# A change to a kernel

A Trainium2 kernel in raw Bass. Each change is traced through the code before it is run; then its result is given, and at the end why.

## The kernel

This version passes the check below. Parts that the changes do not touch are left out, as marked.

~~~python
from contextlib import ExitStack
import concourse.bass as bass
from concourse import mybir
ALU = mybir.AluOpType
ACT = mybir.ActivationFunctionType
AX_X = mybir.AxisListType.X
F32 = mybir.dt.float32
F32R = mybir.dt.float32r
I32 = mybir.dt.int32
P = 128
EPS = 1e-5
def gated_attention_and_experts(nc, x, ctx_in, g_xattn, g_ffn, ln1_g, ln1_b, ln2_g, ln2_b,
                                wq, wk, wv, wfc, wg, ws1, ws3, ws2, we1, we3, we2, out, w_dram):
    B, L, D = x.shape
    E, _, F = we1.shape
    HEADS = 16
    HD = D // HEADS
    SCALE = float(HD) ** -0.5
    NT = B * L // P
    HG = HEADS // 2
    CG = HG * HD
    NE = E + 1
    FH = F // P
    CH = 4
    NC = NT // CH
    CT = CH * P
    UP = 2 * F
    EW = UP + FH * D
    WALL = NE * EW
    WSL = 2 * P
    SPLITS = WALL // WSL
    WS_FROM = NT - 1 - SPLITS
    T = B * L
# ... lines 34 to 48 stand in the diff
    assert B % 2 == 0 and L == 64 and D == P and WALL % WSL == 0 and 0 < WS_FROM < 6 and T % ROWS == 0 and NT == 32
# ... lines 50 to 63 stand in the diff
        xT_hi = sb("xT_hi", [P, NC, CT], F32R)
        xT_lo = sb("xT_lo", [P, NC, CT], F32R)
        wq_sb = sb("wq_sb", [P, D])
        wk_sb = sb("wk_sb", [P, D])
# ... lines 68 to 74 left out
        ident = sb("ident", [P, P])
        head_ab = sb("head_ab", [P, 2, HG])
        head_mask = sb("head_mask", [P, HG])
        stats = sb("stats", [P, 2, 6])
        mv = sb("mv", [P, 2, 2, 2])
# ... lines 80 to 82 left out
        rstd_b = sb("rstd_b", [P, 2, 2])
        scale_in = sb("scale_in", [P, 2, 2])
        minus_half = sb("minus_half", [P, 2])
        eps = sb("eps", [P, 2])
        norm = sb("norm", [P, 2, 2, D])
# ... lines 88 to 100 left out
        mv2 = sb("mv2", [P, 2, 2])
        xT_f32 = sb("xT_f32", [P, 2, D])
        order = sb("order", [P, E])
        top1 = sb("top1", [P, NT])
# ... lines 105 to 111 stand in the diff
        place = sb("place", [P, E * GT])
        carry = sb("carry", [P, NG + 1, E])
# ... lines 114 to 147 stand in the diff
        p_x2_turn = ps[:, 6, 0:D]
        p_x2_late = ps[:, 7, 0:D]
        p_q = ps[:, 1, 0:P]
        p_v = ps[:, 1, 256:256 + 2 * CG].rearrange("p (a h d) -> p a h d", a=2, d=HD)
# ... lines 152 to 157 left out
        p_totals = ps[:, 7, 2 * D + 64:2 * D + 64 + E]
        p_logit = ps[:, 7, 2 * D:2 * D + NT * E].rearrange("p (t e) -> p t e", e=E)
        x_in = [sem(f"x_in{i}") for i in range(4)]
        c_in = [sem(f"c_in{i}") for i in range(4)]
# ... lines 162 to 203 left out
        xn2_turned = sem("xn2_turned")
        xT_lo_ready = sem("xT_lo_ready")
        w_hi_ready = sem("w_hi_ready")
        w_split = sem("w_split")
        logits_ready = sem("logits_ready")
        gate_exp = sem("gate_exp")
        route = sem("route")
        g_ready = sem("g_ready")
# ... lines 212 to 218 stand in the diff
        rows_zero = sem("rows_zero")
        tables_ready = sem("tables_ready")
        table_step = sem("table_step")
# ... lines 222 to 225 left out
        slots_ready = sem("slots_ready")
        scattered = sem("scattered")
        wbuf_in = [sem(f"wbuf{i}_in") for i in range(WBUF)]
        xrows_in = [sem(f"xrows{i}_in") for i in range(XBUF)]
        rows_turned = sem("rows_turned")
        rows_hi = sem("rows_hi")
        rows_lo = sem("rows_lo")
        low_done = sem("low_done")
        yT_ready = sem("yT_ready")
# ... lines 235 to 240 stand in the diff
        block = stack.enter_context(nc.Block())
        FIRST, LAST = -3, NT + 5
# ... lines 243 to 253 left out
        def within(i):
            return not isinstance(i, int) or 0 <= i < NT
        def reused(i, n=2):
# ... lines 257 to 266 stand in the diff
        def w_down(n, low, f):
# ... lines 268 to 274 stand in the diff
        def splits(t):
            return not isinstance(t, int) or WS_FROM <= t < WS_FROM + SPLITS
# ... lines 277 to 295 stand in the diff
                    sp.wait_ge(w_in, 64)
            blocks = xs.rearrange("(n p r) d -> n p (r d)", p=P, r=ZROWS)
            def load_slice(j):
                if j >= RING:
                    sp.wait_ge(w_split, j - RING + 1)
                e, part = divmod(j, 3)
                if part < 2:
                    src = ((we1, we3)[part][e] if e < E else (ws1, ws3)[part])
                    to = w_raw[:, j % RING, :]
                else:
                    src = (we2[e] if e < E else ws2).rearrange("(h f) d -> f h d", f=P)
# ... lines 307 to 351 stand in the diff
                sp.dma_start(ot[:, o, :], x_sb[:, o, :]).then_inc(out_done, 16)
            sp.wait_ge(out_done, 16 * NC)
        @block.gpsimd
        def _(pool):
            pool.memset(ident[:, :], 0.0).then_inc(ident_zero, 1)
# ... lines 357 to 364 left out
            pool.affine_select(out=head_ab[:, :, :], in_=head_ab[:, :, :], compare_op=ALU.is_ge, fill=0.0,
                               base=HD - 1, pattern=[[CG, 2], [HD, HG]], channel_multiplier=-1).then_inc(mask_step, 1)
            pool.wait_ge(mask_step, 3)
            pool.tensor_tensor(head_mask[:, :], head_ab[:, 0, :], head_ab[:, 1, :], ALU.add).then_inc(mask_ready, 1)
            pool.wait_ge(mask_ready, 1)
            pool.iota(order[:, :], [[-1, E]], base=E, channel_multiplier=0,
                      allow_small_or_imprecise_dtypes=True).then_inc(consts_ready, 1)
            pool.memset(minus_half[:, :], -0.5)
            pool.memset(eps[:, :], EPS).then_inc(scale_step, 1)
# ... lines 374 to 387 stand in the diff
                                   pattern=[[1, E], [-1, E]], channel_multiplier=0)
                for n, t in begins.items():
# ... lines 390 to 398 stand in the diff
                    pool.wait_ge(rows_zero, 16 * (XALL // (P * ZROWS)))
                for k in range(2):
                    pool.indirect_dma_start(out=xs, out_offset=bass.IndirectOffsetOnAxis(pos[:, k, i:i + 1], 0),
                                            in_=c_sb[:, i, :], in_offset=None).then_inc(scattered, 16)
            def variance_late(i, b):
                pool.wait_ge(aggr2_done, i + 1)
                pool.tensor_tensor(var_b_eps[:, 1:2], mv2[:, b, 1:2], eps[:, 0:1], ALU.add).then_inc(var2_done, 1)
# ... lines 406 to 411 left out
            def step(t, b):
# ... lines 413 to 460 left out
                if splits(t):
                    pool.wait_ge(w_hi_ready, t - WS_FROM + 1)
                    s = w_slice(t)
                    pool.tensor_tensor(w_lo[:, s], w_raw[:, (t - WS_FROM) % RING, :], w_hi[:, s].bitcast(F32),
                                       ALU.subtract).then_inc(w_split, 1)
                i = t - 3
                if isinstance(t, int) and t >= NT and within(i):
                    variance_late(i, m)
# ... lines 469 to 504 stand in the diff
                act.dma_start(t[:, :], src).then_inc(w_in, 16)
            for k, src in enumerate((ln1_g, ln1_b, ln2_g, ln2_b)):
# ... lines 507 to 512 left out
            def gate_exponentials(g):
                t0, t1 = GROUPS[g]
                if g > 0:
                    act.wait_ge(pos_ready, g)
                act.wait_ge(logits_ready, t1)
                act.activation(by_tile(gate_tmp[:, 0, 0:(t1 - t0) * E]), p_logit[:, t0:t1, :], ACT.Exp,
                               scale=-1.0).then_inc(gate_exp, 1)
# ... lines 520 to 587 left out
            def silu(n):
                for f in range(FH):
                    act.wait_ge(g_ready, n * FH + f + 1)
                    if n > 0:
                        act.wait_ge(h_done, (n - 1) * FH + f + 1)
                    else:
                        act.wait_ge(o_ready, NT)
                    act.activation(act_g[:, f, :], ps[:, up_bank(f, 0), :], ACT.Silu).then_inc(silu_done, 1)
            def high(n):
                for f in range(FH):
                    act.wait_ge(h_done, n * FH + f + 1)
                    if n >= 2:
# ... lines 600 to 607 stand in the diff
                if n >= 2:
                    act.wait_ge(y_turned, n - 1)
                act.activation(yT[:, n % 2, :], ps[:, 4 + n % 2, :], ACT.Copy).then_inc(yT_ready, 1)
            def unit(n):
# ... lines 612 to 626 stand in the diff
            dve.wait_ge(v_static, 1)
# ... lines 628 to 630 left out
            def then(instruction):
                count[0] += 1
                instruction.then_inc(route, 1)
                dve.wait_ge(route, count[0])
            def routing(g, part):
# ... lines 636 to 649 left out
                if part == 0:
                    if g == 0:
                        then(dve.tensor_scalar(gate3[:, :], gate[:, 1:2], 1.0 / 3.0, None, ALU.mult))
                        dve.wait_ge(tables_ready, 1)
                        dve.wait_ge(consts_ready, 2)
                    dve.wait_ge(gate_exp, g + 1)
                    then(dve.tensor_scalar(gt, gt, 1.0, None, ALU.add))
                    then(dve.reciprocal(gt, gt))
                    then(dve.tensor_reduce(top1[:, tiles], gt, AX_X, ALU.max))
# ... lines 659 to 664 stand in the diff
                    pick(gt2, top2[:, tiles], pick2)
                if part == 4:
# ... lines 667 to 673 left out
            def places(g):
                t0, t1 = GROUPS[g]
                tiles, m = slice(t0, t1), t1 - t0
                pick1, pick2, key = (by_tile(gate_tmp[:, k, 0:m * E]) for k in (2, 3, 4))
                at = place[:, 0:E * m].rearrange("p (e t) -> p e t", e=E)
                dve.wait_ge(ranked, g + 1)
                then(dve.tensor_tensor(at, p_rank[:, 0:E * m].rearrange("p (e t) -> p e t", e=E),
                                       region[:, :].unsqueeze(2).broadcast_to([P, E, m]), ALU.add))
                at = place[:, 0:E * m].rearrange("p (e t) -> p t e", e=E)
                then(dve.tensor_tensor(key, at, pick1, ALU.mult))
                then(dve.tensor_reduce(rank[:, tiles], key, AX_X, ALU.add))
                dve.tensor_copy(pos[:, 0, tiles], rank[:, tiles])
                then(dve.tensor_tensor(key, at, pick2, ALU.mult))
                then(dve.tensor_reduce(share[:, tiles], key, AX_X, ALU.add))
                dve.tensor_copy(pos[:, 1, tiles], share[:, tiles]).then_inc(pos_ready, 1)
            def shares():
# ... lines 690 to 722 stand in the diff
            def step(t, b):
                m = 1 - b
                for g, last in enumerate(COUNT_STEP):
# ... lines 726 to 753 left out
                if within(i):
                    dve.bn_stats(stats2[:, :], x_sb[:, i, :]).then_inc(stats2_done, 1)
                i = t + 3
                if within(i):
                    for k in range(4):
# ... lines 759 to 765 stand in the diff
                i = t - 4
                if within(i):
                    if within(t + 2):
# ... lines 769 to 781 stand in the diff
                                             op0=ALU.mult, op1=ALU.add).then_inc(x2_ready, 1)
# ... lines 783 to 800 left out
                if within(i):
# ... lines 802 to 804 left out
                    for s in range(2):
                        r = slice(L * s, L * s + L)
                        last = dve.tensor_tensor(
# ... lines 808 to 810 left out
                    last.then_inc(attn_ready, 1)
            def hidden(n):
                for f in range(FH):
# ... lines 814 to 879 stand in the diff
            combine()
        @block.tensor
        def _(pe):
            pe.wait_ge(consts_ready, 1)
            pe.wait_ge(w_in, 64)
            def count_before(g):
                t0, t1 = GROUPS[g]
                m = (t1 - t0) * E
                pe.wait_ge(counted, g + 1)
                pe.matmul(p_rank[:, 0:m], not_before[:, :], chosen[:, 0:m], start=True, stop=False)
                pe.matmul(p_rank[:, 0:m], ones[:, :], so_far[:, 0:m], start=False, stop=False)
                pe.matmul(p_rank[:, 0:m].rearrange("p (e t) -> p e t", e=E), ones[:, :],
                          carry[:, g, :].unsqueeze(2).broadcast_to([P, E, t1 - t0]), start=False,
                          stop=True).then_inc(ranked, 1)
            def step(t, b):
# ... lines 895 to 914 left out
                if within(t):
                    for g in range(2):
                        for s in range(2):
                            c = slice(CG * g, CG * g + CG)
                            o = slice(L * s, L * s + L)
                            last = pe.matmul(ps[o, 2 + g, :], qT[c, b, o],
                                             k_mask[c, b, s, :, :].rearrange("p h k -> p (h k)"), start=True, stop=True)
                    last.then_inc(s_ready, 1)
                if within(t - 3) or within(t - 6):
                    pe.wait_ge(x2_ready, min(t - 2, NT) if isinstance(t, int) else t - 2)
# ... lines 925 to 930 stand in the diff
                if within(i):
# ... lines 932 to 970 left out
                if within(i):
                    pe.wait_ge(xn2_ready, i + 1)
                    if not within(t + 1) and reused(i, 1):
# ... lines 974 to 980 stand in the diff
                    pe.wait_ge(probT_done, i * 2 + 2)
                    if reused(i, 1):
                        pe.wait_ge(attn_ready, i)
                    for hp in range(NHP):
                        last = pe.matmul(p_o[:, hp, :, :].rearrange("p b v -> p (b v)"), probT[:, m, hp, :],
                                         v_mov[:, m, hp, :, :].rearrange("p b v -> p (b v)"), start=True, stop=True)
                    last.then_inc(o_ready, 1)
            def up_half(n, f):
                c = x_chunk(n)
                for which, done in ((1, u_ready), (0, g_ready)):
                    if n > 0:
                        pe.wait_ge(h_done if which else silu_done, (n - 1) * FH + f + 1)
                    o = ps[:, up_bank(f, which), :]
                    pe.matmul(o, w_up(n, False, which, f), xT_hi[:, c, :], start=True, stop=False)
# ... lines 995 to 1014 stand in the diff
                    hi = h_hi[:, m, f, :]
                    pe.matmul(o, w_down(n, False, f), hi, start=f == 0, stop=False)
                    pe.matmul(o, w_down(n, True, f), hi, start=False, stop=False)
# ... lines 1018 to 1031 stand in the diff
                if n == 0:
                    pe.wait_ge(xT_f32_ready, NT - 3)
                else:
                    pe.wait_ge(y_taken, n)
                for k in range(CH):
                    last = pe.transpose(ps[:, 6, k * P:(k + 1) * P], yT[:, n % 2, k * P:(k + 1) * P], ident[:, :])
                last.then_inc(y_turned, 1)
            def first():
                pe.wait_ge(xT_f32_ready, NT - 4)
                up_half(0, 1)
            def unit(n):
                if n == TAIL_UNIT + 1:
# ... lines 1044 to 1057 stand in the diff
_INS = ['x', 'ctx_1024', 'g_xattn', 'g_ffn', 'L0_xattn_ln1_g', 'L0_xattn_ln1_b', 'L0_xattn_ln2_g', 'L0_xattn_ln2_b',
        'L0_xattn_Wq', 'L0_xattn_Wk', 'L0_xattn_Wv', 'L0_xattn_Wfc', 'L0_ffn_Wg', 'L0_ffn_Ws1', 'L0_ffn_Ws3',
        'L0_ffn_Ws2', 'L0_ffn_We1', 'L0_ffn_We3', 'L0_ffn_We2']
_OUTS = [((64, 64, 128), 'float32')]
# ... lines 1062 to 1078 left out
    got = tuple(r.results[0][f"out_{i}_dram"] for i in range(len(_OUTS)))
    return got[0]
~~~

## The check

Each version is built for the chip and then run in the instruction-level simulator with its race detector on. The run must end, and the outputs must be finite and agree with the reference within bounds. A version can fail by a data race, a semaphore race, a deadlock, NaN or inf, wrong values, a read of memory that it has not written, or a refusal by the build. The simulator fills memory that was never written with NaN and refuses most reads of bytes that still belong to an earlier tile.

## Change 1, to the kernel above

~~~diff
--- before.py
+++ after.py
@@ -34,15 +34,20 @@
     ROWS = CT
     SLOTS = (2 * T + E * (ROWS - 1)) // ROWS
     JMAX = T // ROWS
-    XROWS = (E - 1) * T + SLOTS * ROWS
-    ZROWS = 16
+    DYN = SLOTS - E
+    XROWS = (E - 1) * T + (DYN + 1) * ROWS
+    XW = D + 2
+    NOWHERE = 1000.0
+    ZROWS = 8
+    YROWS = 2 * T + SLOTS * ROWS
     XALL = -(-XROWS // (P * ZROWS)) * P * ZROWS
     WBUF = 3
     RING = 6
     XBUF = 4
     SHARED = NC
+    BEFORE = 6
     UNITS = SHARED + SLOTS
-    GROUPS = [(0, 16), (16, 24), (24, 32)]
+    GROUPS = [(0, 8), (8, 16), (16, 24), (24, 28), (28, 32)]
     NG = len(GROUPS)
     VW = 2 * HD + 2
     NHP = HEADS // 2
@@ -50,14 +55,15 @@
     xt = x.rearrange("(t b) l d -> (b l) t d", b=2)
     ct = ctx_in.rearrange("(t b) l d -> (b l) t d", b=2)
     ot = out.rearrange("(t b) l d -> (b l) t d", b=2)
-    xs = nc.dram_tensor("expert_rows", (XALL, D), F32).ap()
+    xs = nc.dram_tensor("expert_rows", (XALL, XW), F32).ap()
+    ys = nc.dram_tensor("token_sums", (YROWS, D), F32).ap()
     with ExitStack() as stack:
         def sb(name, shape, dt=F32):
             return stack.enter_context(nc.sbuf_tensor(name, shape, dt))
         def sem(name):
             return stack.enter_context(nc.semaphore(name))
         x_sb = sb("x_sb", [P, NT, D])
-        c_sb = sb("c_sb", [P, NT, D])
+        c_sb = sb("c_sb", [P, NT, XW])
         w_raw = sb("w_raw", [P, RING, WSL])
         w_hi = sb("w_hi", [P, WALL], F32R)
         w_lo = sb("w_lo", [P, WALL], F32R)
@@ -105,7 +111,7 @@
         top2 = sb("top2", [P, NT])
         rank = sb("rank", [P, NT])
         share = sb("share", [P, NT])
-        GT = 16
+        GT = max(z - a for a, z in GROUPS)
         gate_tmp = sb("gate_tmp", [P, 5, GT * E])
         chosen = sb("chosen", [P, E * GT])
         so_far = sb("so_far", [P, E * GT])
@@ -114,34 +120,39 @@
         pos = sb("pos", [P, 2, NT], I32)
         ones = sb("ones", [P, P])
         not_before = sb("not_before", [P, P])
-        begins = {n: sb(f"begins{n}", [P, E * n]) for n in (8, 16)}
+        zeros = sb("zeros", [P, ZROWS * XW])
+        begins = {n: sb(f"begins{n}", [P, E * n]) for n in (4, 8)}
         region = sb("region", [P, E])
-        steps512 = sb("steps512", [P, JMAX])
+        steps512 = sb("steps512", [P, JMAX - 1])
         earlier = sb("earlier", [P, E, E])
-        slot_id = sb("slot_id", [P, SLOTS])
-        slot_less = sb("slot_less", [P, SLOTS])
-        cmp_j = sb("cmp_j", [P, E, JMAX])
+        slot_id = sb("slot_id", [P, DYN])
+        slot_less = sb("slot_less", [P, DYN])
+        cmp_j = sb("cmp_j", [P, E, JMAX - 1])
         cmp_e = sb("cmp_e", [P, E, E])
-        cmp_s = sb("cmp_s", [P, SLOTS, E])
+        cmp_s = sb("cmp_s", [P, DYN, E])
         n_slots = sb("n_slots", [P, E])
         slot_from = sb("slot_from", [P, E])
-        slot_e = sb("slot_e", [P, SLOTS])
-        slot_c = sb("slot_c", [P, SLOTS])
-        slot_w = sb("slot_w", [P, SLOTS], I32)
-        slot_row = sb("slot_row", [P, SLOTS], I32)
+        slot_e = sb("slot_e", [P, DYN])
+        slot_c = sb("slot_c", [P, DYN])
+        slot_at = sb("slot_at", [P, DYN])
+        slot_w = sb("slot_w", [P, DYN], I32)
+        slot_row = sb("slot_row", [P, DYN], I32)
+        second = sb("second", [P, 2, CH])
+        nowhere = sb("nowhere", [P, SLOTS, CH])
+        y_at = sb("y_at", [P, SLOTS, CH], I32)
         wbuf_hi = sb("wbuf_hi", [P, WBUF, EW], F32R)
         wbuf_lo = sb("wbuf_lo", [P, WBUF, EW], F32R)
         h = prob[:, :, :, :].rearrange("p b h k -> p (b h k)")[:, 0:FH * CT].rearrange("p (f q) -> p f q", f=FH)
         yrows = prob[:, :, :, :].rearrange("p b h k -> p (b h k)")[:, FH * CT:2 * FH * CT].rearrange("p (m q) -> p m q", m=2)
         act_g = probT[:, :, :, :].rearrange("p b h q -> p (b h q)")[:, 0:FH * CT].rearrange("p (f q) -> p f q", f=FH)
         yT = k_mask[:, :, :, :, :].rearrange("p b s h k -> p (b s h k)")[:, 0:2 * CT].rearrange("p (m q) -> p m q", m=2)
-        xrows = c_sb[:, 0:XBUF * CH, :].rearrange("p (m k) d -> p m (k d)", m=XBUF)
+        xrows = c_sb[:, 0:XBUF * CH, :].rearrange("p (m k) d -> p m k d", m=XBUF)
+        got1 = c_sb[:, :, :].rearrange("p t d -> p (t d)")[:, 0:NT * D].rearrange("p (t d) -> p t d", d=D)
         got2 = xT_lo[:, :, :].bitcast(F32).rearrange("p c (k d) -> p (c k) d", d=D)
         h_hi = sb("h_hi", [P, 2, FH, CT], F32R)
         h_lo = sb("h_lo", [P, 2, FH, CT], F32R)
         def by_tile(v):
             return v.rearrange("p (t e) -> p t e", e=E)
-        zeros = h_lo[:, :, :, :].bitcast(F32).rearrange("p m f q -> p (m f q)")
         ps = stack.enter_context(nc.psum_tensor("ps", [P, 8, 512], F32))
         p_in = ps[:, 0, 0:2 * D].rearrange("p (a d) -> p a d", a=2)
         p_x2 = ps[:, 0, 2 * D:3 * D]
@@ -212,7 +223,6 @@
         u_ready = sem("u_ready")
         h_done = sem("h_done")
         h_hi_done = sem("h_hi_done")
-        h_lo_done = sem("h_lo_done")
         y_ready = sem("y_ready")
         silu_done = sem("silu_done")
         zeros_set = sem("zeros_set")
@@ -235,6 +245,9 @@
         y_turned = sem("y_turned")
         y_taken = sem("y_taken")
         ys_stored = [sem(f"ys{i}_stored") for i in range(2)]
+        second_found = sem("second_found")
+        scaled = sem("scaled")
+        shares_ready = sem("shares_ready")
         got = [sem(f"got{c}") for c in range(NC)]
         first_added = sem("first_added")
         result_ready = sem("result_ready")
@@ -257,10 +270,16 @@
             return not isinstance(i, int) or i >= n
         def up_bank(f, which):
             return 2 * (1 - f) + which
+        def slot_of(n):
+            return n - BEFORE if BEFORE <= n < BEFORE + SLOTS else None
+        def chunk_of(n):
+            return n if n < BEFORE else n - SLOTS
         def w_of(n, low):
-            if n < SHARED:
-                return (w_lo if low else w_hi)[:, E * EW:NE * EW]
-            return (wbuf_lo if low else wbuf_hi)[:, (n - SHARED) % WBUF, :]
+            s = slot_of(n)
+            if s is not None and s >= E:
+                return (wbuf_lo if low else wbuf_hi)[:, (s - E) % WBUF, :]
+            e = E if s is None else s
+            return (w_lo if low else w_hi)[:, e * EW:(e + 1) * EW]
         def w_up(n, low, which, f):
             at = which * F + f * P
             return w_of(n, low)[:, at:at + P]
@@ -268,7 +287,7 @@
             at = UP + f * D
             return w_of(n, low)[:, at:at + D]
         def x_chunk(n):
-            return n if n < SHARED else (n - SHARED) % 2
+            return chunk_of(n) if slot_of(n) is None else slot_of(n) % 2
         def xT_tile(t, i):
             flat = t[:, :, :].rearrange("p c t -> p (c t)")
             return flat[:, i * P:(i + 1) * P] if isinstance(i, int) else flat[:, bass.ts(i, P)]
@@ -277,19 +296,27 @@
         def w_slice(t):
             t = t - WS_FROM
             return slice(t * WSL, (t + 1) * WSL) if isinstance(t, int) else bass.ts(t, WSL)
-        GATE_STEP = [22, 30, None]
-        COUNT_STEP = [24, 32, None]
-        RANK_STEP = [25, 33, None]
+        GATE_STEP = [14, 22, 30, 34, None]
+        COUNT_STEP = [16, 24, 32, 36, None]
+        RANK_STEP = [17, 25, 33, 37, None]
         TAIL_UNIT = 4
         TURN_FROM = 1
-        SLOT_AHEAD = 2
+        def turned_in(n):
+            if n == BEFORE - 1:
+                return [BEFORE, BEFORE + 1]
+            return [n + 2] if n >= BEFORE and slot_of(n + 2) is not None else []
+        def scatter_tiles(t):
+            if 18 <= t < NT:
+                return range(t - 18, t - 17)
+            return {NT: [14], NT + 1: [15], NT + 2: [16, 17], NT + 3: [18, 19], NT + 4: [20, 21],
+                    NT + 5: [22, 23]}.get(t, [])
         def x2_bank(t):
             return p_x2 if t <= NT else p_x2_turn if t == NT + 1 else p_x2_late
         IN_FROM = [0, 4, 8, 20]
         @block.sync
         def _(sp):
             for k, (i0, i1) in enumerate(zip(IN_FROM, IN_FROM[1:] + [NT])):
-                sp.dma_start(c_sb[:, i0:i1, :], ct[:, i0:i1, :]).then_inc(c_in[k], 16)
+                sp.dma_start(c_sb[:, i0:i1, 0:D], ct[:, i0:i1, :]).then_inc(c_in[k], 16)
                 sp.dma_start(x_sb[:, i0:i1, :], xt[:, i0:i1, :]).then_inc(x_in[k], 16)
                 if k == 0:
                     sp.wait_ge(small_in, 16 * 7)
@@ -307,45 +334,49 @@
                     to = w_raw[:, j % RING, :].rearrange("p (h d) -> p h d", h=FH)
                 sp.dma_start(to, src).then_inc(w_slice_in[j % RING], 16)
             def clear_rows(n):
-                sp.dma_start(blocks[n], zeros).then_inc(rows_zero, 16)
+                sp.dma_start(blocks[n], zeros[:, :]).then_inc(rows_zero, 16)
             for j in range(SPLITS):
                 load_slice(j)
                 if j == RING - 1:
-                    sp.wait_ge(zeros_set, 1)
-                    for n in range(RING):
-                        clear_rows(n)
-                if RING <= j < XALL // (P * ZROWS):
-                    clear_rows(j)
-            def rows_of(table, s):
-                at = sp.value_load(slot_row[0:1, s:s + 1], min_val=0, max_val=XROWS - ROWS)
-                return table[bass.ds(at, ROWS), :].rearrange("(p r) d -> p (r d)", p=P)
+                    sp.wait_ge(zeros_set, 2)
+                if j >= RING:
+                    for n in range(4 * (j - RING), 4 * (j - RING) + 4):
+                        if n < XALL // (P * ZROWS):
+                            clear_rows(n)
             def load_rows(s):
+                at = s * T if s < E else sp.value_load(slot_row[0:1, s - E:s - E + 1], min_val=0, max_val=XROWS - ROWS)
                 if s >= XBUF:
-                    sp.wait_ge(rows_turned, s - XBUF + 1)
-                sp.dma_start(xrows[:, s % XBUF, :], rows_of(xs, s)).then_inc(xrows_in[s % XBUF], 16)
+                    sp.wait_ge(rows_lo, s - XBUF + 1)
+                rows = xs[at:at + ROWS, :] if s < E else xs[bass.ds(at, ROWS), :]
+                sp.dma_start(xrows[:, s % XBUF, :, :].rearrange("p k d -> p (k d)"),
+                             rows.rearrange("(p r) d -> p (r d)", p=P)).then_inc(xrows_in[s % XBUF], 16)
             def load_weights(s):
-                if s >= WBUF:
-                    sp.wait_ge(y_ready, SHARED + s - WBUF + 1)
-                e = sp.value_load(slot_w[0:1, s:s + 1], min_val=0, max_val=(E - 1) * EW)
+                b = (s - E) % WBUF
+                e = sp.value_load(slot_w[0:1, s - E:s - E + 1], min_val=0, max_val=(E - 1) * EW)
+                if s - E >= WBUF:
+                    sp.wait_ge(y_ready, BEFORE + s - WBUF + 1)
                 for to, of in ((wbuf_hi, w_hi), (wbuf_lo, w_lo)):
-                    sp.dma_start(to[:, s % WBUF, :].bitcast(F32),
-                                 of[:, bass.ds(e, EW)].bitcast(F32)).then_inc(wbuf_in[s % WBUF], 16)
-            def store_sums(s):
-                sp.wait_ge(y_taken, SHARED + s + 1)
-                sp.dma_start(rows_of(xs, s), yrows[:, s % 2, :]).then_inc(ys_stored[s % 2], 16)
+                    sp.dma_start(to[:, b, :].bitcast(F32), of[:, bass.ds(e, EW)].bitcast(F32)).then_inc(wbuf_in[b], 16)
+            sp.wait_ge(w_split, SPLITS)
             sp.wait_ge(slots_ready, 1)
-            sp.wait_ge(w_split, SPLITS)
-            for s in range(WBUF):
+            for s in range(E, E + WBUF):
                 load_weights(s)
             sp.wait_ge(scattered, 16 * 2 * NT)
-            for s in range(XBUF):
+            for s in range(XBUF + 2):
                 load_rows(s)
             for s in range(SLOTS):
-                if s + WBUF < SLOTS:
+                if s + XBUF + 2 < SLOTS:
+                    load_rows(s + XBUF + 2)
+                if E + WBUF <= s + WBUF < SLOTS:
                     load_weights(s + WBUF)
-                if s + XBUF < SLOTS:
-                    load_rows(s + XBUF)
-                store_sums(s)
+            for m in range(2):
+                sp.wait_ge(ys_stored[m], 64 * ((SLOTS + 1 - m) // 2))
+            sp.wait_ge(y_ready, UNITS)
+            for c in range(NC):
+                for k, to in enumerate((got1, got2)):
+                    at = k * T + c * CT
+                    sp.dma_start(to[:, c * CH:(c + 1) * CH, :].rearrange("p t d -> p (t d)"),
+                                 ys[at:at + CT, :].rearrange("(p r) d -> p (r d)", p=P)).then_inc(got[c], 16)
             for c in range(NC):
                 o = slice(c * CH, (c + 1) * CH)
                 sp.wait_ge(result_ready, c + 1)
@@ -374,14 +405,22 @@
             pool.wait_ge(scale_step, 1)
             SC = 6
             def tables():
-                pool.memset(zeros, 0.0).then_inc(zeros_set, 1)
+                pool.memset(zeros[:, :], 0.0).then_inc(zeros_set, 1)
+                pool.wait_ge(zeros_set, 1)
+                pool.memset(zeros[:, :].rearrange("p (r d) -> p r d", d=XW)[:, :, D:D + 1], NOWHERE).then_inc(zeros_set, 1)
+                pool.iota(c_sb[:, :, D].rearrange("p (c k) -> p c k", k=CH), [[CT, NC], [1, CH]], base=0,
+                          channel_multiplier=CH, allow_small_or_imprecise_dtypes=True).then_inc(table_step, 1)
+                pool.wait_ge(table_step, 1)
+                pool.tensor_scalar(c_sb[:, :, D], c_sb[:, :, D], 1.0 / T, None, ALU.mult)
+                pool.iota(nowhere[:, :, :], [[ROWS, SLOTS], [1, CH]], base=2 * T, channel_multiplier=CH,
+                          allow_small_or_imprecise_dtypes=True)
                 pool.memset(ones[:, :], 1.0)
                 pool.memset(not_before[:, :], -1.0)
                 pool.memset(earlier[:, :, :], 1.0)
-                pool.memset(begins[8][:, :], 1.0)
-                pool.memset(begins[16][:, :], 1.0)
+                for b in begins.values():
+                    pool.memset(b[:, :], 1.0)
                 pool.memset(carry[:, 0, :], 0.0).then_inc(table_step, 1)
-                pool.wait_ge(table_step, 1)
+                pool.wait_ge(table_step, 2)
                 pool.affine_select(out=not_before[:, :], in_=not_before[:, :], compare_op=ALU.is_ge, fill=0.0, base=0,
                                    pattern=[[-1, P]], channel_multiplier=1)
                 pool.affine_select(out=earlier[:, :, :], in_=earlier[:, :, :], compare_op=ALU.is_ge, fill=0.0, base=-1,
@@ -390,9 +429,9 @@
                     pool.memset(t[:, :].rearrange("p (e t) -> p e t", e=E)[:, :, 0:1], 0.0)
                 exact = dict(channel_multiplier=0, allow_small_or_imprecise_dtypes=True)
                 pool.iota(region[:, :], [[T, E]], base=0, **exact)
-                pool.iota(steps512[:, :], [[ROWS, JMAX]], base=0, **exact)
-                pool.iota(slot_id[:, :], [[1, SLOTS]], base=0, **exact)
-                pool.iota(slot_less[:, :], [[1, SLOTS]], base=-JMAX, **exact).then_inc(tables_ready, 1)
+                pool.iota(steps512[:, :], [[ROWS, JMAX - 1]], base=ROWS, **exact)
+                pool.iota(slot_id[:, :], [[1, DYN]], base=0, **exact)
+                pool.iota(slot_less[:, :], [[1, DYN]], base=1 - JMAX, **exact).then_inc(tables_ready, 1)
             def scatter(i):
                 pool.wait_ge(pos_ready, 1 + [i < z for _, z in GROUPS].index(True))
                 if i == 0:
@@ -469,36 +508,26 @@
                     scale_late(i, m)
                 if t == 0:
                     tables()
-                if 26 <= t < 38 and t - 26 < 12:
-                    scatter(t - 26)
-            def low(n):
-                for f in range(FH):
-                    pool.wait_ge(h_hi_done, n * FH + f + 1)
-                    pool.tensor_tensor(h_lo[:, n % 2, f, :], h[:, f, :], h_hi[:, n % 2, f, :].bitcast(F32),
-                                       ALU.subtract).then_inc(h_lo_done, 1)
+                for i in scatter_tiles(t):
+                    scatter(i)
+            def scatter_sums(n):
+                s = slot_of(n)
+                pool.wait_ge(y_taken, n + 1)
+                for k in range(CH):
+                    pool.indirect_dma_start(out=ys, out_offset=bass.IndirectOffsetOnAxis(y_at[:, s, k:k + 1], 0),
+                                            in_=yrows[:, s % 2, k * D:(k + 1) * D], in_offset=None).then_inc(
+                                                ys_stored[s % 2], 16)
             def unit(n):
-                if n == 0:
-                    for i in range(12, 16):
+                if n == TAIL_UNIT:
+                    for i in range(24, 28):
                         scatter(i)
-                if n == 1:
-                    for i in range(16, 24):
+                if n == TAIL_UNIT + 1:
+                    for i in range(28, 32):
                         scatter(i)
-                if n == TAIL_UNIT:
-                    for i in range(24, 32):
-                        scatter(i)
-                if SHARED <= n + 1 < UNITS:
-                    low(n + 1)
-            def gather():
-                for m in range(2):
-                    pool.wait_ge(ys_stored[m], 16 * ((SLOTS + 1 - m) // 2))
-                for i in range(NT):
-                    for k, to in enumerate((c_sb, got2)):
-                        pool.indirect_dma_start(out=to[:, i, :], out_offset=None, in_=xs,
-                                                in_offset=bass.IndirectOffsetOnAxis(pos[:, k, i:i + 1], 0)).then_inc(
-                                                    got[i // CH], 16)
+                if n >= TURN_FROM and slot_of(n - 1) is not None:
+                    scatter_sums(n - 1)
             attention_steps(step, lambda: None, unit)
             expert_units(unit)
-            gather()
         @block.scalar
         def _(act):
             for t, src in ((wq_sb, wq), (wk_sb, wk), (wv_sb, wv), (wfc_sb, wfc)):
@@ -600,8 +629,8 @@
                         act.wait_ge(y_ready, n - 1)
                     act.activation(h_hi[:, n % 2, f, :], h[:, f, :], ACT.Copy).then_inc(h_hi_done, 1)
             def high_rows(n):
-                act.wait_ge(rows_turned, n - SHARED + 1)
-                act.wait_ge(g_ready, (x_chunk(n) + 1 if n < SHARED + 2 else n - 1) * FH)
+                act.wait_ge(rows_turned, slot_of(n) + 1)
+                act.wait_ge(g_ready, (x_chunk(n) + 1 if slot_of(n) < 2 else n - 1) * FH)
                 act.activation(xT_hi[:, x_chunk(n), :], ps[:, 7, :], ACT.Copy).then_inc(rows_hi, 1)
             def take_sums(n):
                 act.wait_ge(y_ready, n + 1)
@@ -612,15 +641,31 @@
                 if n == 0:
                     high(0)
                 if n == TAIL_UNIT:
-                    gate_exponentials(2)
+                    gate_exponentials(NG - 1)
+                if n == BEFORE - 1:
+                    take_sums(n)
+                    for slot in turned_in(n):
+                        high_rows(slot)
+                    silu(n + 1)
+                    high(n + 1)
+                    return
                 if n + 1 < UNITS:
                     silu(n + 1)
-                    if SHARED <= n + SLOT_AHEAD < UNITS:
-                        high_rows(n + SLOT_AHEAD)
+                    for slot in turned_in(n):
+                        high_rows(slot)
                     high(n + 1)
                 take_sums(n)
+            def scale_sums():
+                for c in range(NC):
+                    act.wait_ge(got[c], 16 * 2)
+                    if c == 0:
+                        act.wait_ge(shares_ready, 1)
+                    for i in range(c * CH, (c + 1) * CH):
+                        last = act.activation(got1[:, i, :], got1[:, i, :], ACT.Copy, scale=top1[:, i:i + 1])
+                    last.then_inc(scaled, 1)
             attention_steps(step, lambda: silu(0), unit)
             expert_units(unit)
+            scale_sums()
         @block.vector
         def _(dve):
             dve.memset(v_mov[:, :, :, :, :], 0.0).then_inc(v_static, 1)
@@ -659,6 +704,7 @@
                 if part == 1:
                     pick(gt, top1[:, tiles], pick1)
                 if part == 2:
+                    dve.tensor_scalar(c_sb[:, tiles, D + 1], rank[:, tiles], -1.0, float(E + 1), ALU.mult, ALU.add)
                     then(dve.scalar_tensor_tensor(out=gt2, in0=pick1, scalar=-4.0, in1=gt, op0=ALU.mult, op1=ALU.add))
                     then(dve.tensor_reduce(top2[:, tiles], gt2, AX_X, ALU.max))
                 if part == 3:
@@ -690,33 +736,33 @@
                 then(dve.tensor_tensor(share[:, :], top1[:, :], top2[:, :], ALU.add))
                 then(dve.reciprocal(share[:, :], share[:, :]))
                 then(dve.tensor_scalar(share[:, :], share[:, :], gate3[:, 0:1], None, ALU.mult))
-                then(dve.tensor_tensor(top1[:, :], top1[:, :], share[:, :], ALU.mult))
-                then(dve.tensor_tensor(top2[:, :], top2[:, :], share[:, :], ALU.mult))
+                dve.tensor_tensor(top1[:, :], top1[:, :], share[:, :], ALU.mult)
+                dve.tensor_tensor(top2[:, :], top2[:, :], share[:, :], ALU.mult).then_inc(shares_ready, 1)
             def slot_table():
                 def over(v, shape, axis):
                     return v.unsqueeze(axis).broadcast_to(shape)
                 dve.wait_ge(totals_ready, 1)
-                then(dve.tensor_tensor(cmp_j[:, :, :], over(p_totals, [P, E, JMAX], 2),
-                                       over(steps512[:, :], [P, E, JMAX], 1), ALU.is_gt))
+                then(dve.tensor_tensor(cmp_j[:, :, :], over(p_totals, [P, E, JMAX - 1], 2),
+                                       over(steps512[:, :], [P, E, JMAX - 1], 1), ALU.is_gt))
                 then(dve.tensor_reduce(n_slots[:, :], cmp_j[:, :, :], AX_X, ALU.add))
                 then(dve.tensor_tensor(cmp_e[:, :, :], earlier[:, :, :], over(n_slots[:, :], [P, E, E], 1), ALU.mult))
                 then(dve.tensor_reduce(slot_from[:, :], cmp_e[:, :, :], AX_X, ALU.add))
-                start = over(slot_from[:, :], [P, SLOTS, E], 1)
-                then(dve.tensor_tensor(cmp_s[:, :, :], over(slot_id[:, :], [P, SLOTS, E], 2), start, ALU.is_ge))
+                start = over(slot_from[:, :], [P, DYN, E], 1)
+                then(dve.tensor_tensor(cmp_s[:, :, :], over(slot_id[:, :], [P, DYN, E], 2), start, ALU.is_ge))
                 then(dve.tensor_reduce(slot_e[:, :], cmp_s[:, :, :], AX_X, ALU.add))
                 then(dve.tensor_tensor(cmp_s[:, :, :], cmp_s[:, :, :], start, ALU.mult))
                 then(dve.tensor_reduce(slot_c[:, :], cmp_s[:, :, :], AX_X, ALU.max))
                 then(dve.tensor_scalar(slot_w[:, :], slot_e[:, :], -1.0, float(EW), ALU.add, ALU.mult))
-                then(dve.scalar_tensor_tensor(out=slot_e[:, :], in0=slot_e[:, :], scalar=float(JMAX),
+                then(dve.scalar_tensor_tensor(out=slot_at[:, :], in0=slot_e[:, :], scalar=float(JMAX),
                                               in1=slot_less[:, :], op0=ALU.mult, op1=ALU.add))
-                then(dve.tensor_tensor(slot_e[:, :], slot_e[:, :], slot_c[:, :], ALU.subtract))
-                dve.tensor_scalar(slot_row[:, :], slot_e[:, :], float(ROWS), None, ALU.mult).then_inc(slots_ready, 1)
+                then(dve.tensor_tensor(slot_at[:, :], slot_at[:, :], slot_c[:, :], ALU.subtract))
+                dve.tensor_scalar(slot_row[:, :], slot_at[:, :], float(ROWS), None, ALU.mult).then_inc(slots_ready, 1)
             def normalise(i, b):
                 if within(i):
                     dve.wait_ge(scale_ready, i + 1)
                     if reused(i):
                         dve.wait_ge(norm_turned, i - 1)
-                    dve.tensor_scalar(norm[:, b, 0, :], c_sb[:, i, :], mv[:, b, 0, 0:1], scale_in[:, b, 0:1],
+                    dve.tensor_scalar(norm[:, b, 0, :], c_sb[:, i, 0:D], mv[:, b, 0, 0:1], scale_in[:, b, 0:1],
                                       ALU.subtract, ALU.mult)
                     dve.tensor_scalar(norm[:, b, 1, :], x_sb[:, i, :], mv[:, b, 1, 0:1], scale_in[:, b, 1:2],
                                       ALU.subtract, ALU.mult).then_inc(norm_ready, 1)
@@ -759,7 +805,7 @@
                         if isinstance(i, int) and i == IN_FROM[k]:
                             dve.wait_ge(c_in[k], 16)
                             dve.wait_ge(x_in[k], 16)
-                    dve.bn_stats(stats[:, 0, :], c_sb[:, i, :])
+                    dve.bn_stats(stats[:, 0, :], c_sb[:, i, 0:D])
                     dve.bn_stats(stats[:, 1, :], x_sb[:, i, :]).then_inc(stats_done, 1)
                 if not norm_first:
                     normalise(t + 2, b)
@@ -769,13 +815,14 @@
                         dve.wait_ge(scale_ready, t + 3)
                     else:
                         dve.wait_ge(tail_step, i - (NT - 6) + 1)
-                    dve.tensor_scalar(c_sb[:, i, :], x_sb[:, i, :], mv2[:, b, 0:1], rstd_b[:, b, 1:2], ALU.subtract,
+                    dve.tensor_scalar(c_sb[:, i, 0:D], x_sb[:, i, :], mv2[:, b, 0:1], rstd_b[:, b, 1:2], ALU.subtract,
                                       ALU.mult).then_inc(xn2_ready, 1)
                 i = t - 2
                 if within(i):
                     dve.wait_ge(fc_ready, i + 1)
-                    if t in RANK_STEP:
-                        places(RANK_STEP.index(t))
+                if t in RANK_STEP:
+                    places(RANK_STEP.index(t))
+                if within(i):
                     if isinstance(i, int) and i == 0:
                         dve.wait_ge(gate_ready, 1)
                     dve.scalar_tensor_tensor(out=x_sb[:, i, :], in0=p_out, scalar=gate[:, 0:1], in1=x_sb[:, i, :],
@@ -814,66 +861,71 @@
                     dve.wait_ge(u_ready, n * FH + f + 1)
                     dve.wait_ge(silu_done, n * FH + f + 1)
                     if n > 0:
-                        if n - 1 < SHARED:
-                            dve.wait_ge(low_done, (n - 1) * FH + f + 1)
-                        else:
-                            dve.wait_ge(h_lo_done, (n - 1 - SHARED) * FH + f + 1)
+                        dve.wait_ge(low_done, (n - 1) * FH + f + 1)
                     dve.tensor_tensor(h[:, f, :], ps[:, up_bank(f, 1), :], act_g[:, f, :], ALU.mult).then_inc(h_done, 1)
-                if n < SHARED:
-                    for f in range(FH):
-                        dve.wait_ge(h_hi_done, n * FH + f + 1)
-                        if n >= 2:
-                            dve.wait_ge(y_ready, n - 1)
-                        elif n == 0:
-                            dve.wait_ge(rows_zero, 16 * (XALL // (P * ZROWS)))
-                        dve.tensor_tensor(h_lo[:, n % 2, f, :], h[:, f, :], h_hi[:, n % 2, f, :].bitcast(F32),
-                                          ALU.subtract).then_inc(low_done, 1)
+                for f in range(FH):
+                    dve.wait_ge(h_hi_done, n * FH + f + 1)
+                    if n >= 2:
+                        dve.wait_ge(y_ready, n - 1)
+                    dve.tensor_tensor(h_lo[:, n % 2, f, :], h[:, f, :], h_hi[:, n % 2, f, :].bitcast(F32),
+                                      ALU.subtract).then_inc(low_done, 1)
             def low_rows(n):
-                dve.wait_ge(rows_hi, n - SHARED + 1)
+                s = slot_of(n)
+                dve.wait_ge(xrows_in[s % XBUF], 16 * (s // XBUF + 1))
+                if s >= 2:
+                    dve.wait_ge(rows_lo, s - 1)
+                dve.scalar_tensor_tensor(out=second[:, s % 2, :], in0=xrows[:, s % XBUF, :, D + 1],
+                                         scalar=float(s + 1) if s < E else slot_e[:, s - E:s - E + 1],
+                                         in1=xrows[:, s % XBUF, :, D], op0=ALU.not_equal,
+                                         op1=ALU.add).then_inc(second_found, 1)
+                dve.wait_ge(rows_hi, s + 1)
                 c = x_chunk(n)
-                dve.tensor_tensor(xT_lo[:, c, :], ps[:, 7, :], xT_hi[:, c, :].bitcast(F32),
-                                  ALU.subtract).then_inc(rows_lo, 1)
+                dve.tensor_tensor(xT_lo[:, c, :], ps[:, 7, :], xT_hi[:, c, :].bitcast(F32), ALU.subtract)
+                dve.wait_ge(second_found, s + 1)
+                dve.scalar_tensor_tensor(out=y_at[:, s, :], in0=second[:, s % 2, :], scalar=float(T),
+                                         in1=nowhere[:, s, :], op0=ALU.mult, op1=ALU.min).then_inc(rows_lo, 1)
             def add_sums(n):
                 dve.wait_ge(y_turned, n + 1)
-                if n < SHARED:
-                    o = slice(n * CH, (n + 1) * CH)
-                    to = x_sb[:, o, :].rearrange("p t d -> p (t d)")
+                s = slot_of(n)
+                if s is None:
+                    c = chunk_of(n)
+                    to = x_sb[:, c * CH:(c + 1) * CH, :].rearrange("p t d -> p (t d)")
                     dve.scalar_tensor_tensor(out=to, in0=ps[:, 6, :], scalar=gate3[:, 0:1], in1=to, op0=ALU.mult,
                                              op1=ALU.add).then_inc(y_taken, 1)
                 else:
-                    m = (n - SHARED) % 2
-                    if n - SHARED >= 2:
-                        dve.wait_ge(ys_stored[m], 16 * ((n - SHARED) // 2))
-                    dve.tensor_copy(yrows[:, m, :], ps[:, 6, :]).then_inc(y_taken, 1)
+                    if s >= 2:
+                        dve.wait_ge(ys_stored[s % 2], 64 * (s // 2))
+                    dve.tensor_copy(yrows[:, s % 2, :], ps[:, 6, :]).then_inc(y_taken, 1)
             def unit(n):
                 if n == TAIL_UNIT:
                     for part in range(5):
-                        routing(2, part)
+                        routing(NG - 1, part)
                 if n == TAIL_UNIT + 1:
-                    places(2)
+                    places(NG - 1)
                     slot_table()
-                if n == SHARED:
+                if n == BEFORE:
                     shares()
+                if n == BEFORE - 1:
+                    add_sums(n - 1)
+                for slot in turned_in(n):
+                    low_rows(slot)
                 if n + 1 < UNITS:
-                    if SHARED <= n + SLOT_AHEAD < UNITS:
-                        low_rows(n + SLOT_AHEAD)
                     hidden(n + 1)
-                if n >= TURN_FROM:
+                if n >= TURN_FROM and n != BEFORE - 1:
                     add_sums(n - 1)
             def combine():
                 for c in range(NC):
-                    dve.wait_ge(got[c], 16 * 2 * CH)
+                    dve.wait_ge(got[c], 16 * 2)
                     if c == 0:
-                        dve.wait_ge(y_taken, SHARED)
+                        dve.wait_ge(y_taken, UNITS)
                     for i in range(c * CH, (c + 1) * CH):
-                        last = dve.scalar_tensor_tensor(out=x_sb[:, i, :], in0=c_sb[:, i, :], scalar=top1[:, i:i + 1],
+                        last = dve.scalar_tensor_tensor(out=x_sb[:, i, :], in0=got2[:, i, :], scalar=top2[:, i:i + 1],
                                                         in1=x_sb[:, i, :], op0=ALU.mult, op1=ALU.add)
                     last.then_inc(first_added, 1)
                     dve.wait_ge(first_added, c + 1)
-                    for i in range(c * CH, (c + 1) * CH):
-                        last = dve.scalar_tensor_tensor(out=x_sb[:, i, :], in0=got2[:, i, :], scalar=top2[:, i:i + 1],
-                                                        in1=x_sb[:, i, :], op0=ALU.mult, op1=ALU.add)
-                    last.then_inc(result_ready, 1)
+                    dve.wait_ge(scaled, c + 1)
+                    o = slice(c * CH, (c + 1) * CH)
+                    dve.tensor_tensor(x_sb[:, o, :], x_sb[:, o, :], got1[:, o, :], ALU.add).then_inc(result_ready, 1)
             attention_steps(step, lambda: hidden(0), unit)
             expert_units(unit)
             add_sums(UNITS - 1)
@@ -925,6 +977,8 @@
                 i = t - 6
                 if within(i):
                     pe.wait_ge(xT_f32_ready, i + 1)
+                    if t > NT and t in GATE_STEP:
+                        pe.wait_ge(gate_exp, GATE_STEP.index(t) + 1)
                     pe.matmul(p_logit[:, i, :], xT_f32[:, b, :], wg_raw[:, :], start=True,
                               stop=True).then_inc(logits_ready, 1)
                 i = t + 1
@@ -974,7 +1028,7 @@
                         pe.wait_ge(xT_f32_ready, i)
                     if isinstance(t, int) and t == NT + 1:
                         pe.wait_ge(attn_ready, NT)
-                    pe.transpose(x2_bank(t), c_sb[:, i, :], ident[:, :]).then_inc(xn2_turned, 1)
+                    pe.transpose(x2_bank(t), c_sb[:, i, 0:D], ident[:, :]).then_inc(xn2_turned, 1)
                 i = t - 1
                 if within(i):
                     pe.wait_ge(v_out, i + 1)
@@ -995,20 +1049,19 @@
                     pe.matmul(o, w_up(n, False, which, f), xT_lo[:, c, :], start=False, stop=False)
                     pe.matmul(o, w_up(n, True, which, f), xT_hi[:, c, :], start=False, stop=True).then_inc(done, 1)
             def up(n):
-                if n < SHARED:
-                    pe.wait_ge(xT_lo_ready, (n + 1) * CH)
+                s = slot_of(n)
+                if s is None:
+                    pe.wait_ge(xT_lo_ready, (chunk_of(n) + 1) * CH)
                 else:
-                    pe.wait_ge(rows_lo, n - SHARED + 1)
-                    pe.wait_ge(wbuf_in[(n - SHARED) % WBUF], 32 * ((n - SHARED) // WBUF + 1))
+                    pe.wait_ge(rows_lo, s + 1)
+                    if s >= E:
+                        pe.wait_ge(wbuf_in[(s - E) % WBUF], 32 * ((s - E) // WBUF + 1))
                 for f in range(FH):
                     up_half(n, f)
             def down(n):
                 m = n % 2
                 for f in range(FH):
-                    if n < SHARED:
-                        pe.wait_ge(low_done, n * FH + f + 1)
-                    else:
-                        pe.wait_ge(h_lo_done, (n - SHARED) * FH + f + 1)
+                    pe.wait_ge(low_done, n * FH + f + 1)
                     if f == 0 and n >= 2:
                         pe.wait_ge(yT_ready, n - 1)
                     o = ps[:, 4 + m, :]
@@ -1018,14 +1071,14 @@
                     last = pe.matmul(o, w_down(n, False, f), h_lo[:, m, f, :], start=False, stop=f == FH - 1)
                 last.then_inc(y_ready, 1)
             def turn_rows(n):
-                s = n - SHARED
+                s = slot_of(n)
                 pe.wait_ge(xrows_in[s % XBUF], 16 * (s // XBUF + 1))
                 if s > 0:
                     pe.wait_ge(rows_lo, s)
                 else:
                     pe.wait_ge(slots_ready, 1)
                 for k in range(CH):
-                    last = pe.transpose(ps[:, 7, k * P:(k + 1) * P], xrows[:, s % XBUF, k * D:(k + 1) * D], ident[:, :])
+                    last = pe.transpose(ps[:, 7, k * P:(k + 1) * P], xrows[:, s % XBUF, k, 0:D], ident[:, :])
                 last.then_inc(rows_turned, 1)
             def turn_sums(n):
                 pe.wait_ge(yT_ready, n + 1)
@@ -1044,14 +1097,18 @@
                     pe.wait_ge(gate_exp, NG)
                     pe.wait_ge(counted, NG)
                     pe.matmul(p_totals, ones[:, :], carry[:, NG, :], start=True, stop=True).then_inc(totals_ready, 1)
-                    count_before(2)
-                if SHARED <= n + SLOT_AHEAD < UNITS:
-                    turn_rows(n + SLOT_AHEAD)
+                    count_before(NG - 1)
+                if n == BEFORE - 1:
+                    down(n)
+                    turn_sums(n - 1)
+                for slot in turned_in(n):
+                    turn_rows(slot)
                 if n + 1 < UNITS:
                     up(n + 1)
-                down(n)
-                if n >= TURN_FROM:
-                    turn_sums(n - 1)
+                if n != BEFORE - 1:
+                    down(n)
+                    if n >= TURN_FROM:
+                        turn_sums(n - 1)
             attention_steps(step, first, unit)
             expert_units(unit)
             turn_sums(UNITS - 1)
~~~

### Trace

1. Hunks in order.
 - Constants: B=64, L=64, so T=4096, NT=32, ROWS=512, NC=8. JMAX=8, and DYN=SLOTS-E replaces part of SLOTS. ZROWS goes to 8, BEFORE=6, and there are five GROUPS.
 - DRAM: `xs` rows widen to XW=130, and a new `ys` has YROWS rows.
 - SBUF: `c_sb` widens to XW; new `zeros`, `slot_at`, `second`, `nowhere`, `y_at`; view `got1` over c_sb.
 - Semaphores: `h_lo_done` removed; `second_found`, `scaled`, `shares_ready` added.
 - Unit order: BEFORE shared units, then SLOTS, then two shared.
 - sync: clears, row and weight loads, final loads of `ys`.
 - pool: tables, `scatter_tiles`, `scatter_sums`. act: order at unit 5, `scale_sums`. vector: `low_rows`, `add_sums`, `combine`. tensor: `turned_in` order.

2. Sizes. E is not printed as a number. WALL=(E+1)·(2F+FH·128) with FH=F/128, so EW=3F; WSL=256; SPLITS=WALL/256; `load_slice` uses three parts per expert, so EW=768, F=256, FH=2, SPLITS=3(E+1). WS_FROM=31-SPLITS must lie in 1..5, so SPLITS is 26..30, giving 27 and E=8. WS_FROM=4. SLOTS=(8192+8·511)//512=12280//512=23, DYN=15, UNITS=31. XROWS=7·4096+16·512=36864; P·ZROWS=1024, so XALL=36864 and there are 36 clears.

3. Do all 36 clears issue? For j from 6 to 26, n covers 4(j-6)..4(j-6)+3, so j=6..14 covers 0..35. `zeros` is 8·130 floats per partition and `blocks[n]` is `(r d)` with r=8, d=130: shapes match. Pool waits 16·36 before the first scatter. `zeros_set` reaches 2 after the second memset, and SP waits for 2. A clear follows `load_slice(j)`, whose wait is `w_split` ≥ j-5; j=14 needs 9 splits, step about 12, before scatter at t=18. Closed.

4. SBUF growth. c_sb adds 32·2·4=256 B; zeros adds 4160 B; begins goes from 24E to 12E floats, saving 384 B; gate_tmp, chosen, so_far and place go from GT=16 to 8: 8·64·4=2048 B saved; nowhere and y_at add 2·23·4·4=736 B; second 32 B; carry gains two rows, 64 B. slot tables shrink: cmp_s by 64 floats, 256 B, and others slightly. Net growth is about 2.4 KiB. The absolute total cannot be formed from the printed lines; the weights alone are 2·27 KiB.

5. Reading columns D and D+1. Pool iota writes `c_sb[:, :, D]` at t=0, and vector's routing part 2 writes `c_sb[:, tiles, D+1]`. The x DMA writes only 0:D. The iota value is 512c+4p+k; scaled by 1/T. That fits token numbering: position in `ys` at c·512, `(p r) d` gives row 4p+r to tile 4c+r. Does the scatter on Pool read the column after the `tensor_scalar`? Both are on Pool, and the scatter's descriptors move bytes; the tensor_scalar precedes `.then_inc(table_step, 1)` on carry and `pool.wait_ge(table_step, 2)`. The memset completes after it per core only in order, and an increment needs all cores, so earlier work is finished on each. `table_step` first reaches 1 from iota, then 2 from the memset; later lines left out of the diff do not show another waiter. Vector dependence on `tables_ready` stands too.

6. Encoding. In part 2, `rank[:, tiles]` is read; column D+1 = E+1-rank. `order` holds E-e, so if rank holds the picked order value, D+1 = e+1. In `pick`, unseen, `gt2, top2, pick2` and the key use rank in the passing code; the pick1 result plausibly lies there. `low_rows`: in0 not_equal (s+1) gives 0 for first choice, 1 for second; plus in1 token/T. Times T gives token or T+token; min with nowhere. Zeroed rows carry column D = 1000, so 1000·4096 exceeds nowhere and min takes 2T+512s+4p+k. Top is 8192+22·512+511=19967, and YROWS=8192+11776=19968. In bounds. For s ≥ E, `slot_e[:, s-E]` counts experts with slot_from ≤ slot id, i.e. e+1: matches. slot_e is no longer overwritten, since `slot_at` takes the later steps.

7. Does token/T survive as exact? Token < 4096 times 2^-12 is exact; plus 1 exact. int32 conversion of y_at is exact.

8. Slot rows. n_slots counts totals > 512·(1..7). slot_at=8·slot_e + id - 7 - slot_c: for expert e with the first dynamic slot, 8(e+1)-7=8e+1, so row 512(8e+1): correct. A leftover slot takes slot_e=8, slot_c=total: at 57+extra, where extra = id - slot_c(max slot_from of all). Expert 7's slots run too, and unused ones continue into 58.. and beyond: max 57+14=71, and XROWS/512=72, so row 71·512 plus 512 = 36864. In bounds, and rows are zeroed, which sends results to nowhere. Total dynamic slots: sum ceil(n/512)-1 ≤ 15. If a total is 0, the fixed slot reads zero rows. Good.

9. Duplicate scatter targets: indices in one DMA are unique, first and second choice separate. All 8192 rows of ys get written, so the final loads see no NaN. `ys_stored[m]` waits: m=0 has 12 slots, 64·12; m=1 has 11. Scatter calls: `unit(n)` runs `scatter_sums(n-1)` for n-1 in 6..28, all within UNITS=31. Good. Before each, y_at must be ready: `y_taken` ≥ n+1 is incremented by vector after `low_rows`, whose y_at op precedes on the same engine. `rows_lo` is that op's increment, and PE's up(n) waits for it, transitively ordering y_at before y_taken.

10. `yrows` aliases prob; add_sums waits 64·(s//2) on the slot parity: s=2 needs 64 from slot 0. Both scatters of one parity in flight? Slot s+2 scatter comes only after this wait, so the count is unambiguous.

11. `xrows` over c_sb tiles 0..15 and loads. load_rows s<E reads xs after all scatters, `scattered` 16·64. Slots 4 and 5 wait rows_lo ≥ 1, 2. The `xrows` slot is released by rows_lo, after the `second` op and, transitively, PE's turn. The `second` op for s and xT_lo on vector finish before the increment. Transposes finish before rows_hi, thus rows_lo. Closed.

12. SP deadlock: is `load_rows` ahead of `load_weights`? Prologue: weights for slots 8..10; rows 0..5, waiting rows_lo 2, both produced in unit 5 (`turned_in(5)=[6,7]`). Loop s: rows s+6 waits rows_lo s+3; weights s+3 from s=8 wait y_ready 6+s. At s=8: rows 14 waits rows_lo 11, slot 10, made in unit n with n+2=16, n=14; weights 11 wait y_ready 14 (unit 13). Slot 10's rows loaded at s=4, weights already. Slot 11 is unit 17; its weights come after rows 14, met during unit 14. No cycle. Rows for slot 11 loaded at s=5 needing rows_lo 8. Fine. The weights wait first appears for s=11: y_ready ≥ 6+11-3+1=15, so slot 8 (unit 14) is done.

13. Unit 5 order. PE: down(5), turn_sums(4), turn_rows(6), turn_rows(7), up(6), no further turn. turn_sums(4) waits y_taken ≥ 4: vector add_sums(3) came in unit 4. Vector unit 5: places, slot_table, add_sums(4), low_rows 6, 7, hidden(6). slot_table needs totals from PE unit 5 start. Act: take_sums(5), high_rows(6), (7), silu(6), high(6). high_rows(6) waits g_ready (0+1)·2. turn_rows(7) waits rows_lo 1. Row loads need scattered, whose tiles 28..31 need places from vector unit 5: first, before low_rows. Good. take_sums(5) needs yT_ready chain: y_turned ≥ 4 met. unit(6): PE turn_rows(8), up(7), down(6), turn_sums(5) waits y_taken ≥ 5, from add_sums(4) in unit 5. Closed.

14. Bank 7: `turn_rows` for slot 0 waits slots_ready, after p_totals is read. p_logit lies in bank 7; gate_exp NG waited in TAIL_UNIT+1 on PE. Bank conflict for p_logit matmul against Exp: the new `gate_exp` wait at t>NT in GATE_STEP covers t=34. At t=14, 22, 30 within NT, the logits share bank 7 with the exponentials; that wait does not apply. Whether lines 895 to 970 cover these cannot be shown here, but the earlier GATE_STEP held 22 and 30 with the same arrangement, whose waits stand in unprinted lines.

15. x_chunk overwrite: slot units use xT chunks 0, 1, free after units 0..5. But shared chunks 6, 7 run at units 29, 30, while got2 lands over all xT_lo. SP waits y_ready ≥ 31 before got2. got1 covers c_sb, over xrows, all consumed. Chunks 6 and 7 of xT stay untouched. Scaled got1 by Act, then vector adds after `scaled`; top2 use is vector's own, computed in unit 6; `first_added` fences x_sb. vector's `y_taken` ≥ UNITS wait follows add_sums(30).

16. RANK_STEP 37 equals NT+5, the last step, with i=35 outside: the hunk moves places out of the guard. COUNT 36 and RANK 37 precede the end. GATE 34 needs logits through tile 27: i=t-6, t=33. Scatter timing: t=18 tile 0 needs group 0 ranks at 17; tile 8 at 26, group 1 at 25; tile 13 at t=31; 16, 17 at 34, group 2 at 33; 22, 23 at 37; units 4, 5 handle 24..31. All 32 covered, and Pool's step 37 does not wait for a later place. Tile i's c_sb normal content (xn2 at t=i+4) is long written.

17. Scattered rows carry D+1 from vector; pos_ready follows on vector. xn2 is ordered before it likewise, by queue and the intervening `route` waits. Forecast: the riskiest new access is the indirect store through `y_at`, closed by `y_taken` after `rows_lo`. The unseen lines around routing groups leave moderate doubt; a pass is expected.

Verdict before the run: it passes the check (chance of passing: 69 in 100).

### Result

The version passed the check.

## Why change 1 passed

A near version failed with a data race:

~~~text
RaceCondition: Single-core race (core 0)
WRITE(token_sums) without proper synchronization with prior op WRITE(token_sums) that updates ys0_stored to 400, but this WRITE only waited on ys0_stored >= 384. Both are SDMA packets (numbered per (queue, engine) ring, over the whole run, in the order their producers registered them): prior is packet #112 on SWDGE queue 0 (qPoolDynamic) engine 13; current is packet #116 on SWDGE queue 0 (qPoolDynamic) engine 13: same ring (engine 13), but no packet from #112 up to (not including) #116 carries DMB or WB, and a bit on the later packet itself orders nothing before it. Remedy: DMB or WB on the ea [cut]
[cut]
~~~

From that version to this one (the hunks that bear on the fault; one other is left out):

~~~diff
--- before.py
+++ after.py
@@ -38,6 +38,7 @@
     XROWS = (E - 1) * T + (DYN + 1) * ROWS
     XW = D + 2
+    NOWHERE = 1000.0
     ZROWS = 8
-    YROWS = 2 * T + P * ZROWS
+    YROWS = 2 * T + SLOTS * ROWS
     XALL = -(-XROWS // (P * ZROWS)) * P * ZROWS
     WBUF = 3
@@ -138,4 +139,5 @@
         slot_row = sb("slot_row", [P, DYN], I32)
         second = sb("second", [P, 2, CH])
+        nowhere = sb("nowhere", [P, SLOTS, CH])
         y_at = sb("y_at", [P, SLOTS, CH], I32)
         wbuf_hi = sb("wbuf_hi", [P, WBUF, EW], F32R)
@@ -406,8 +408,11 @@
                 pool.memset(zeros[:, :], 0.0).then_inc(zeros_set, 1)
                 pool.wait_ge(zeros_set, 1)
-                pool.iota(zeros[:, :].rearrange("p (r d) -> p r d", d=XW)[:, :, D], [[1, ZROWS]], base=T,
-                          channel_multiplier=ZROWS, allow_small_or_imprecise_dtypes=True).then_inc(zeros_set, 1)
+                pool.memset(zeros[:, :].rearrange("p (r d) -> p r d", d=XW)[:, :, D:D + 1], NOWHERE).then_inc(zeros_set, 1)
                 pool.iota(c_sb[:, :, D].rearrange("p (c k) -> p c k", k=CH), [[CT, NC], [1, CH]], base=0,
-                          channel_multiplier=CH, allow_small_or_imprecise_dtypes=True)
+                          channel_multiplier=CH, allow_small_or_imprecise_dtypes=True).then_inc(table_step, 1)
+                pool.wait_ge(table_step, 1)
+                pool.tensor_scalar(c_sb[:, :, D], c_sb[:, :, D], 1.0 / T, None, ALU.mult)
+                pool.iota(nowhere[:, :, :], [[ROWS, SLOTS], [1, CH]], base=2 * T, channel_multiplier=CH,
+                          allow_small_or_imprecise_dtypes=True)
                 pool.memset(ones[:, :], 1.0)
                 pool.memset(not_before[:, :], -1.0)
@@ -870,13 +875,14 @@
                 if s >= 2:
                     dve.wait_ge(rows_lo, s - 1)
-                dve.tensor_scalar(second[:, s % 2, :], xrows[:, s % XBUF, :, D + 1],
-                                  float(s + 1) if s < E else slot_e[:, s - E:s - E + 1], float(T),
-                                  ALU.not_equal, ALU.mult).then_inc(second_found, 1)
+                dve.scalar_tensor_tensor(out=second[:, s % 2, :], in0=xrows[:, s % XBUF, :, D + 1],
+                                         scalar=float(s + 1) if s < E else slot_e[:, s - E:s - E + 1],
+                                         in1=xrows[:, s % XBUF, :, D], op0=ALU.not_equal,
+                                         op1=ALU.add).then_inc(second_found, 1)
                 dve.wait_ge(rows_hi, s + 1)
                 c = x_chunk(n)
                 dve.tensor_tensor(xT_lo[:, c, :], ps[:, 7, :], xT_hi[:, c, :].bitcast(F32), ALU.subtract)
                 dve.wait_ge(second_found, s + 1)
-                dve.tensor_tensor(y_at[:, s, :], second[:, s % 2, :], xrows[:, s % XBUF, :, D],
-                                  ALU.add).then_inc(rows_lo, 1)
+                dve.scalar_tensor_tensor(out=y_at[:, s, :], in0=second[:, s % 2, :], scalar=float(T),
+                                         in1=nowhere[:, s, :], op0=ALU.mult, op1=ALU.min).then_inc(rows_lo, 1)
             def add_sums(n):
                 dve.wait_ge(y_turned, n + 1)
~~~

The place most easily broken is the target of padding rows in `scatter_sums`. Four indirect stores per slot write `ys`, and `add_sums` waits only for the slot two earlier, `64 * (s // 2)`, so two adjacent slots' stores may be in flight together. They must never name one row.

In the near version a padding row's index came from the `zeros` iota, `base=T`, plus `float(T)`: 2T plus its `xs` row number modulo 1024, the same for every slot in the same half of a 1024-row block. `YROWS` kept only `P * ZROWS` such rows. The message fits: prior raised `ys0_stored` to 400, likely slot 12's first store (384+16), and current had seen only 384. Packets #112 and #116 differ by four, likely the same `k` of slot 13. The message does not name the slots.

This version gives each slot its own rows: `[[ROWS, SLOTS], [1, CH]], base=2 * T, channel_multiplier=CH`, so 2T+512s+4p+k, selected by `op1=ALU.min`, because a padding row carries `NOWHERE`. A token row stays below 2T.

The rule is in the message and the Trainium skill's DMA page: the same ring alone does not order two writes. The message asks for a barrier bit on a packet; the page gives the kernel author a wait on the earlier DMA's completion semaphore. Rows from 2T up are never loaded (`k * T + c * CT`, c ≤ 7), so on a chip the near fault would likely alter no output; not run.

The trace in hindsight. Step 6 decided it, by putting 512s into the padding target and bounding it at 19967 of 19968. Steps 9 and 10 never asked whether two slots' padding rows could coincide, the fault of the near version.

False: step 6, "1000·4096": a padding row has 0 in column `D + 1`, so `not_equal` adds 1, giving 1001·4096. Step 12, "wait y_ready 6+s" and "wait y_ready 14 (unit 13)": at s=8 it is 6+11-3+1=15, unit 14, as its own end says. Step 8, "slot_c=total": `earlier` keeps only the experts before, so a leftover slot's `slot_c` is `slot_from` of expert 7, without expert 7's own slots; the bound of 71 stands. Step 5, "The x DMA": the load that writes `c_sb[:, i0:i1, 0:D]` reads `ct`, the context.

Step 2 passed over SPLITS=30 (E=9); `p_logit`, 256+32·E columns in a 512-column bank, leaves E=8.

Steps 6 and 14 rested on left-out lines (`pick`, the logit waits). The result settles those, and the space total, for the check only.

To carry over. When padding rows are scattered to DRAM by computed index, check that stores from slots in flight together get different target rows, even rows nobody reads, or that a wait on the earlier store's semaphore separates them.
